# Rebalancing the prologue: low-half normalisation and k_head clearing on GpSimd, direct 32-row score products for the first two batches, per-head copy semaphores, new filler matmuls

A Trainium2 kernel in raw Bass, reviewed for correctness before it was run.

## The reference

~~~python
import numpy as np
import jax
import jax.numpy as jnp
def _softmax(x, axis=-1):
    return jax.nn.softmax(x, axis=axis)
def _gelu(x):
    return jax.nn.gelu(x, approximate=True)
def _silu(x):
    return jax.nn.silu(x)
def _sigmoid(x):
    return jax.nn.sigmoid(x)
def _layernorm(x, axis=-1, eps=1e-05):
    m = jnp.mean(x, axis=axis, keepdims=True)
    v = jnp.var(x, axis=axis, keepdims=True)
    return (x - m) / jnp.sqrt(v + eps)
def _scatter_add(tgt, idx, src, axis=0):
    return tgt.at[idx].add(src)
def _segment_sum(src, seg, n):
    return jax.ops.segment_sum(src, seg, n)
kernel_name = 'mk_conv_seq_d1_conv_nchw256_r4_e1305b'
def setup_inputs(seed: int=0):
    np.random.seed(seed)
    _w = jnp.asarray
    def _rec_inputs():
        import jax
        import jax.numpy as jnp
        _gk = jax.random.key(seed)
        x = -0.0002928 + 1 * jax.random.normal(jax.random.fold_in(_gk, 1), (4, 64, 16, 16), jnp.float32)
        return x
    x = _rec_inputs()
    def _L0_conv_setup():
        import jax, jax.numpy as jnp
        import numpy as np
        NUM_HEADS = 4
        NUM_GROUPS = 8
        EPS = 1e-05
        key = jax.random.key(seed)
        ks = jax.random.split(key, 4)
        B, C, H, W = (4, 64, 16, 16)
        x = jax.random.normal(ks[0], (B, C, H, W), dtype=jnp.float32)
        gn_w = jnp.ones((C,), dtype=jnp.float32)
        gn_b = jnp.zeros((C,), dtype=jnp.float32)
        w_qkv = jax.random.normal(ks[1], (3 * C, C), dtype=jnp.float32) * (1.0 / np.sqrt(C))
        b_qkv = jnp.zeros((3 * C,), dtype=jnp.float32)
        w_proj = jax.random.normal(ks[2], (C, C), dtype=jnp.float32) * (1.0 / np.sqrt(C))
        b_proj = jnp.zeros((C,), dtype=jnp.float32)
        return {'x': x, 'gn_w': gn_w, 'gn_b': gn_b, 'w_qkv': w_qkv, 'b_qkv': b_qkv, 'w_proj': w_proj, 'b_proj': b_proj}
    _L0_conv_all = _L0_conv_setup()
    _L0_conv_in = {k: v for k, v in _L0_conv_all.items() if k in ('gn_w', 'gn_b', 'w_qkv', 'b_qkv', 'w_proj', 'b_proj')}
    del _L0_conv_all
    return {'x': x, 'L0_conv_gn_w': _L0_conv_in['gn_w'], 'L0_conv_gn_b': _L0_conv_in['gn_b'], 'L0_conv_w_qkv': _L0_conv_in['w_qkv'], 'L0_conv_b_qkv': _L0_conv_in['b_qkv'], 'L0_conv_w_proj': _L0_conv_in['w_proj'], 'L0_conv_b_proj': _L0_conv_in['b_proj']}
def reference(x, L0_conv_gn_w, L0_conv_gn_b, L0_conv_w_qkv, L0_conv_b_qkv, L0_conv_w_proj, L0_conv_b_proj):
    import jax
    import jax.numpy as jnp
    def _L0_conv_ref(x, gn_w, gn_b, w_qkv, b_qkv, w_proj, b_proj):
        import jax, jax.numpy as jnp
        import numpy as np
        NUM_HEADS = 4
        NUM_GROUPS = 8
        EPS = 1e-05
        B, C, H, W = x.shape
        N = H * W
        nh = NUM_HEADS
        dh = C // nh
        xg = x.reshape(B, NUM_GROUPS, C // NUM_GROUPS, N)
        mu = jnp.mean(xg, axis=(2, 3), keepdims=True)
        var = jnp.var(xg, axis=(2, 3), keepdims=True)
        h = ((xg - mu) * jax.lax.rsqrt(var + EPS)).reshape(B, C, N)
        h = h * gn_w[None, :, None] + gn_b[None, :, None]
        qkv = jnp.einsum('oc,bcn->bon', w_qkv, h) + b_qkv[None, :, None]
        q, k, v = jnp.split(qkv, 3, axis=1)
        q = q.reshape(B, nh, dh, N)
        k = k.reshape(B, nh, dh, N)
        v = v.reshape(B, nh, dh, N)
        scores = jnp.einsum('bhdi,bhdj->bhij', q, k) / jnp.sqrt(jnp.array(dh, dtype=x.dtype))
        attn = jax.nn.softmax(scores, axis=-1)
        out = jnp.einsum('bhij,bhdj->bhdi', attn, v).reshape(B, C, N)
        out = jnp.einsum('oc,bcn->bon', w_proj, out) + b_proj[None, :, None]
        return x + out.reshape(B, C, H, W)
    def _gn(v, G=32, eps=1e-05):
        B_, C_, H_, W_ = v.shape
        g = v.reshape(B_, G, C_ // G, H_, W_)
        m = jnp.mean(g, axis=(2, 3, 4), keepdims=True)
        s = jnp.var(g, axis=(2, 3, 4), keepdims=True)
        return ((g - m) / jnp.sqrt(s + eps)).reshape(v.shape)
    def _ln_c(v, eps=1e-06):
        m = jnp.mean(v, axis=1, keepdims=True)
        s = jnp.var(v, axis=1, keepdims=True)
        return (v - m) / jnp.sqrt(s + eps)
    def _ln_t(v, eps=1e-05):
        m = jnp.mean(v, axis=-1, keepdims=True)
        s = jnp.var(v, axis=-1, keepdims=True)
        return (v - m) / jnp.sqrt(s + eps)
    def _to_tokens(v):
        B_, C_, H_, W_ = v.shape
        return v.reshape(B_, C_, H_ * W_).transpose(0, 2, 1)
    def _from_tokens(t, like):
        B_, C_, H_, W_ = like.shape
        return t.transpose(0, 2, 1).reshape(B_, C_, H_, W_)
    x = _L0_conv_ref(x, L0_conv_gn_w, L0_conv_gn_b, L0_conv_w_qkv, L0_conv_b_qkv, L0_conv_w_proj, L0_conv_b_proj)
    return x
_drawn_inputs = setup_inputs
def setup_inputs(seed=0):
    import zlib
    import numpy as np
    out = dict(_drawn_inputs(seed))
    spreads = {'L0_conv_gn_w': (1.0, 0.2),
     'L0_conv_gn_b': (0.0, 0.1),
     'L0_conv_b_qkv': (0.0, 0.1),
     'L0_conv_b_proj': (0.0, 0.1)}
    factors = {}
    for name, (base, spread) in spreads.items():
        noise = np.random.default_rng([zlib.crc32(name.encode()), seed]).standard_normal(out[name].shape)
        drawn = base * np.exp(spread * noise) if base else spread * noise
        out[name] = jnp.asarray(drawn.astype(out[name].dtype))
    for name, factor in factors.items():
        out[name] = (out[name] * factor).astype(out[name].dtype)
    return out
~~~

## The kernel before

This version passed the check below.

~~~python
from contextlib import ExitStack
import concourse.bass as bass
from concourse import mybir
ALU = mybir.AluOpType
ACT = mybir.ActivationFunctionType
AX_X = mybir.AxisListType.X
F32 = mybir.dt.float32
F16 = mybir.dt.float16
def groupnorm_attention(
    nc: bass.Bass,
    x: bass.AP,
    gn_w: bass.AP,
    gn_b: bass.AP,
    w_qkv: bass.AP,
    b_qkv: bass.AP,
    w_proj: bass.AP,
    b_proj: bass.AP,
    out: bass.AP,
):
    P = 128
    B, C, HH, WW = x.shape
    N = HH * WW
    NH = 4
    D = C // NH
    GROUPS = 8
    GC = C // GROUPS
    EPS = 1e-5
    SCALE = 1.0 / float(D) ** 0.5
    T = B // 2
    NT = N // P
    Q = P // NH
    MS = 64.0
    RS = 2
    RT = 2
    RP = 8
    WARM = (4, 2, 6)
    assert C * 2 == P and D * 2 == Q and N == 2 * P and B == 4
    x_v = x.rearrange("(t p) c h w -> (p c) t (h w)", p=2)
    out_v = out.rearrange("(t p) c h w -> (p c) t (h w)", p=2)
    WR = 3 * C // 2
    with ExitStack() as ctx:
        def sb(name, shape, dt):
            return ctx.enter_context(nc.sbuf_tensor(name, shape, dt))
        def psum(name, cols):
            return ctx.enter_context(nc.psum_tensor(name, [P, cols], F32))
        def sem(name):
            return ctx.enter_context(nc.semaphore(name))
        x_sb = sb("x_sb", [P, T, N], F32)
        w_rows = sb("w_rows", [WR, 2, C], F32)
        wp_rows = sb("wp_rows", [C, C], F32)
        gn_rows = sb("gn_rows", [2, 2, C], F32)
        bh_rows = sb("bh_rows", [2, NH, 2, D], F32)
        bc_rows = sb("bc_rows", [2, 2, C], F32)
        ident = sb("ident", [P, P], F32)
        zeros = sb("zeros", [P, 512], F16)
        ident16 = sb("ident16", [P, P], F16)
        minus16 = sb("minus16", [P, P], F16)
        group_avg = sb("group_avg", [P, P], F32)
        minus_half = sb("minus_half", [P, T], F32)
        half_cols = sb("half_cols", [P, 3], F32)
        gn_c = sb("gn_c", [P, 2], F32)
        b_h = sb("b_h", [P, 2], F32)
        b_c = sb("b_c", [P, 2], F32)
        kb = sb("kb", [P, 2], F32)
        w16 = sb("w16", [P, 2, 5 * C], F16)
        wp_t = sb("wp_t", [C, C], F32)
        bn = sb("bn", [P, T, 6], F32)
        st = sb("st", [P, 3, T], F32)
        gst = sb("gst", [P, 3, T], F32)
        msq = sb("msq", [P, T], F32)
        ex = sb("ex", [P, T], F32)
        ve = sb("ve", [P, T], F32)
        rstd = sb("rstd", [P, T], F32)
        ga = sb("ga", [P, T], F32)
        mga = sb("mga", [P, T], F32)
        gb = sb("gb", [P, T], F32)
        hn = sb("hn", [P, T, N], F32)
        h16 = sb("h16", [P, B, N], F16)
        q_hi = sb("q_hi", [P, B, N], F16)
        q_lom = sb("q_lom", [P, B, N], F16)
        k_hi2 = sb("k_hi2", [P, 2, N], F16)
        k_all = sb("k_all", [P, B, 2, N], F16)
        k_head = sb("k_head", [P, B, NH, 2, N], F16)
        v_sb = sb("v_sb", [P, B, NT, NH, Q], F32)
        mx = sb("mx", [P, B, NT, NH], F32)
        m_cols = sb("m_cols", [P, 2, NT, P], F16)
        probs = sb("probs", [P, RP, NT * N], F32)
        o_sb = sb("o_sb", [P, B, N], F32)
        rden = sb("rden", [P, B, NT * NH], F32)
        o_n = sb("o_n", [P, B, NT * NH, D], F32)
        ont_sb = sb("ont_sb", [C, B, N], F32)
        y_sb = sb("y_sb", [P, T, N], F32)
        ps_s = psum("ps_s", RS * 512)
        ps_t = psum("ps_t", RT * 512)
        ps_q = [psum(f"ps_q{i}", 512) for i in range(2)]
        ps_k = psum("ps_k", 512)
        ps_o = psum("ps_o", 512)
        x_in = [sem(f"x_in{t}") for t in range(T)]
        wqkv_in = sem("wqkv_in")
        wproj_in = sem("wproj_in")
        gn_in = sem("gn_in")
        bh_in = sem("bh_in")
        bc_in = sem("bc_in")
        ident_set = sem("ident_set")
        const_set = sem("const_set")
        pool_chain = sem("pool_chain")
        zeros_set = sem("zeros_set")
        mz_set = sem("mz_set")
        ones_set = sem("ones_set")
        bh_set = sem("bh_set")
        bias_set = sem("bias_set")
        bn_set = sem("bn_set")
        half_set = sem("half_set")
        zt_set = sem("zt_set")
        k0z_set = sem("k0z_set")
        khi_set = sem("khi_set")
        dve_chain = sem("dve_chain")
        wt_done = sem("wt_done")
        gnt_done = sem("gnt_done")
        bt_done = sem("bt_done")
        wpt_done = sem("wpt_done")
        gnc_set = sem("gnc_set")
        bc_set = sem("bc_set")
        wp_set = sem("wp_set")
        const16_set = sem("const16_set")
        whi_set = sem("whi_set")
        w16_set = sem("w16_set")
        st_set = sem("st_set")
        gst_done = sem("gst_done")
        ve_set = sem("ve_set")
        rstd_set = sem("rstd_set")
        hn_set = sem("hn_set")
        gb_set = sem("gb_set")
        hhi_set = sem("hhi_set")
        h16_set = sem("h16_set")
        q_done = sem("q_done")
        k_done = sem("k_done")
        qhi_set = sem("qhi_set")
        k2_set = sem("k2_set")
        k1_set = sem("k1_set")
        khead_set = sem("khead_set")
        v_done = sem("v_done")
        v_set = sem("v_set")
        kd_set = [sem(f"kd_set{b}") for b in range(1, B)]
        s_done = sem("s_done")
        max_done = sem("max_done")
        mcols_set = sem("mcols_set")
        m_done = sem("m_done")
        qlom_set = sem("qlom_set")
        t_done = sem("t_done")
        exp_done = sem("exp_done")
        pv_done = sem("pv_done")
        o_set = sem("o_set")
        ot_done = sem("ot_done")
        on_set = sem("on_set")
        ont_done = sem("ont_done")
        ont_set = sem("ont_set")
        y_done = sem("y_done")
        fin_set = sem("fin_set")
        out_done = sem("out_done")
        def half(b):
            return slice((b % 2) * C, (b % 2) * C + C)
        def quad(h):
            return slice(h * Q, h * Q + Q)
        wt_qk = ps_t[:, 0:2 * C].rearrange("p (g d) -> p g d", d=D).unsqueeze(2).to_broadcast([P, 2 * NH, 2, D])
        wt_v = ps_t[:, 2 * C:3 * C]
        def w_part(part, v):
            if v:
                return w16[:, part, 4 * C:5 * C]
            return w16[:, part, 0:4 * C].rearrange("p (g r d) -> p g r d", r=2, d=D)
        block = ctx.enter_context(nc.Block())
        @block.sync
        def _(sp):
            sp.dma_start(x_sb[:, 0, :], x_v[:, 0, :]).then_inc(x_in[0], 16)
            sp.dma_start(x_sb[:, 1, :], x_v[:, 1, :]).then_inc(x_in[1], 16)
            sp.dma_start(w_rows[:], w_qkv.rearrange("(t p) c -> p t c", t=2)).then_inc(wqkv_in, 16)
            for i, src in enumerate((gn_w, gn_b)):
                sp.dma_start(gn_rows[i:i + 1], src.rearrange("(a c) -> a c", a=1).unsqueeze(1).to_broadcast([1, 2, C])
                             ).then_inc(gn_in, 16)
            sp.dma_start(wp_rows[:], w_proj).then_inc(wproj_in, 16)
            for i, src in enumerate((b_qkv[2 * C:3 * C], b_proj)):
                sp.dma_start(bc_rows[i:i + 1], src.rearrange("(a c) -> a c", a=1).unsqueeze(1).to_broadcast([1, 2, C])
                             ).then_inc(bc_in, 16)
            for b in range(1, B):
                sp.wait_ge(k1_set, b + 1)
                sp.wait_ge(k2_set, b + 1)
                sp.wait_ge(zeros_set, b)
                for h in range(NH):
                    sp.dma_start(k_head[quad(h), b, h, :, :], k_all[quad(h), b, :, :]).then_inc(kd_set[b - 1], 16)
            for t in range(T):
                sp.wait_ge(fin_set, 2 * t + 2)
                sp.dma_start(out_v[:, t, :], y_sb[:, t, :]).then_inc(out_done, 16)
            sp.wait_ge(out_done, 16 * T)
        @block.gpsimd
        def _(pool):
            n = [0]
            def link(ins):
                n[0] += 1
                ins.then_inc(pool_chain, 1)
                pool.wait_ge(pool_chain, n[0])
            link(nc.gpsimd.memset(ident[:], 0.0))
            nc.gpsimd.affine_select(out=ident[:], in_=ident[:], compare_op=ALU.not_equal, fill=1.0, base=0,
                                    pattern=[[-1, P]], channel_multiplier=1).then_inc(ident_set, 1)
            link(nc.gpsimd.memset(group_avg[:], 1.0 / GC))
            ga_v = group_avg[:].rearrange("p (g c) -> p g c", c=GC)
            link(nc.gpsimd.affine_select(out=ga_v, in_=ga_v, compare_op=ALU.is_ge, fill=0.0, base=0,
                                         pattern=[[-GC, P // GC], [0, GC]], channel_multiplier=1))
            link(nc.gpsimd.affine_select(out=ga_v, in_=ga_v, compare_op=ALU.is_ge, fill=0.0, base=GC - 1,
                                         pattern=[[GC, P // GC], [0, GC]], channel_multiplier=-1))
            nc.gpsimd.memset(minus_half[:], -0.5).then_inc(const_set, 1)
            for i in range(2):
                src = b_qkv[i * C:i * C + C].rearrange("(a h d) -> a h d", a=1, h=NH)
                pool.dma_start(bh_rows[i:i + 1], src.unsqueeze(2).to_broadcast([1, NH, 2, D])).then_inc(bh_in, 16)
            pool.wait_ge(ve_set, 1)
            nc.gpsimd.tensor_tensor(rstd[:], ve[:], minus_half[:], ALU.pow).then_inc(rstd_set, 1)
            nc.gpsimd.memset(m_cols[:].rearrange("p a t n -> p (a t n)").bitcast(F32), 0.0).then_inc(mz_set, 1)
            nc.gpsimd.memset(v_sb[:].rearrange("p b t h e -> p (b t h) e")[:, :, D:Q], 1.0).then_inc(ones_set, 1)
            for b in range(1, B):
                nc.gpsimd.memset(k_head[:, b].rearrange("p h b n -> p (h b n)").bitcast(F32), 0.0).then_inc(zeros_set, 1)
        @block.tensor
        def _(pe):
            def scores(b, h):
                u = b * NH + h
                if b == 0:
                    pe.wait_ge(khead_set, u + 1)
                elif h == 0:
                    pe.wait_ge(kd_set[b - 1], 16 * NH)
                pe.wait_ge(qhi_set, b + 1)
                if u >= RS:
                    pe.wait_ge(max_done, u - RS + 1)
                for qt in range(NT):
                    r = (u % RS) * 512 + qt * N
                    mm = nc.tensor.matmul(ps_s[:, r:r + N], q_hi[:, b, qt * P:qt * P + P], k_head[:, b, h, 0, :],
                                          start=True, stop=True)
                mm.then_inc(s_done, 1)
            def scores_t(b, h):
                u = b * NH + h
                if b == 0:
                    pe.wait_ge(khead_set, NH + h + 1)
                if h == 0:
                    pe.wait_ge(qlom_set, b + 1)
                if u < RT:
                    pe.wait_ge(bc_set, 1)
                if u >= RT:
                    pe.wait_ge(exp_done, u - RT + 1)
                for kt in range(NT):
                    r = (u % RT) * 512 + kt * N
                    ks = slice(kt * P, kt * P + P)
                    nc.tensor.matmul(ps_t[:, r:r + N], k_head[:, b, h, 0, ks], q_hi[:, b, :],
                                     start=True, stop=False)
                    mm = nc.tensor.matmul(ps_t[:, r:r + N], k_head[:, b, h, 1, ks], q_lom[:, b, :],
                                          start=False, stop=True)
                mm.then_inc(t_done, 1)
            def q_proj(b):
                pe.wait_ge(h16_set, b + 1)
                if b >= 2:
                    pe.wait_ge(qlom_set, b - 1)
                for part in range(2):
                    mm = nc.tensor.matmul(ps_q[b % 2][:, 0:N], w16[:, part, 0:P], h16[:, b, :],
                                          start=(part == 0), stop=(part == 1))
                mm.then_inc(q_done, 1)
            def k_proj(b):
                pe.wait_ge(h16_set, b + 1)
                if b >= 1:
                    pe.wait_ge(k1_set, b)
                    pe.wait_ge(k2_set, b)
                for part in range(2):
                    mm = nc.tensor.matmul(ps_k[:, 0:N], w16[:, part, P:2 * P], h16[:, b, :],
                                          start=(part == 0), stop=(part == 1))
                mm.then_inc(k_done, 1)
            def v_proj(b):
                pe.wait_ge(h16_set, b + 1)
                for kt in range(NT):
                    for part in range(2):
                        r = (b * NT + kt) * C
                        mm = nc.tensor.matmul(ps_o[:, r:r + C], h16[:, b, kt * P:kt * P + P], w16[:, part, 2 * P:2 * P + C],
                                              start=(part == 0), stop=(part == 1))
                if b == B - 1:
                    mm.then_inc(v_done, 1)
            def low_and_max(b):
                ps = ps_q[b % 2]
                nc.tensor.matmul(ps[:, 0:N], minus16[:], q_hi[:, b, :], start=False, stop=True, skip_group_check=True)
                pe.wait_ge(mcols_set, b + 1)
                for qt in range(NT):
                    mm = nc.tensor.matmul(ps[:, qt * P:qt * P + P], m_cols[:, b % 2, qt, :], ident16[:],
                                          start=False, stop=True, skip_group_check=True)
                mm.then_inc(m_done, 1)
            def weighted_values(b):
                if b == 0:
                    pe.wait_ge(v_set, 1)
                    pe.wait_ge(ones_set, 1)
                if b >= 1:
                    pe.wait_ge(fin_set, b)
                pe.wait_ge(exp_done, (b + 1) * NH)
                for kt in range(NT):
                    for h in range(NH):
                        mm = nc.tensor.matmul(ps_o[quad(h), 0:N], v_sb[:, b, kt, h, :],
                                              probs[:, (b * NH + h) % RP, kt * N:kt * N + N],
                                              start=(kt == 0), stop=(kt == NT - 1), skip_group_check=True)
                mm.then_inc(pv_done, 1)
            def turn_out(b):
                pe.wait_ge(o_set, b + 1)
                for qt in range(NT):
                    mm = nc.tensor.transpose(ps_o[:, qt * P:qt * P + P], o_sb[:, b, qt * P:qt * P + P], ident[:])
                mm.then_inc(ot_done, 1)
            def turn_back(b):
                pe.wait_ge(on_set, b + 1)
                for qt in range(NT):
                    mm = nc.tensor.transpose(ps_o[0:C, N + qt * P:N + qt * P + P],
                                             o_n[:, b, qt * NH:qt * NH + NH, :].rearrange("p h d -> p (h d)"), ident[:])
                mm.then_inc(ont_done, 1)
            def project(b):
                pe.wait_ge(ont_set, b + 1)
                nc.tensor.matmul(ps_o[half(b), 0:N], wp_t[:], ont_sb[:, b, :], start=True, stop=True).then_inc(y_done, 1)
            def keep_busy(products):
                for _ in range(products):
                    nc.tensor.matmul(ps_s[:, 512:1024], zeros[:, 0:P], zeros[:], start=True, stop=True)
            pe.wait_ge(ident_set, 1)
            pe.wait_ge(wqkv_in, 16)
            for p in range(2):
                for t in range(2):
                    mm = nc.tensor.matmul(ps_t[half(p), t * WR:t * WR + WR], w_rows[:, t, :], ident[0:WR, 0:WR],
                                          start=True, stop=True)
            mm.then_inc(wt_done, 1)
            pe.wait_ge(const_set, 1)
            pe.wait_ge(st_set, 1)
            nc.tensor.matmul(ps_o[:, 0:3 * T], group_avg[:], st[:].rearrange("p a t -> p (a t)"),
                             start=True, stop=True).then_inc(gst_done, 1)
            pe.wait_ge(gn_in, 32)
            nc.tensor.transpose(ps_k[:, 0:2], gn_rows[:].rearrange("p a c -> p (a c)"), ident[0:2, 0:2]
                                ).then_inc(gnt_done, 1)
            pe.wait_ge(zt_set, 1)
            keep_busy(WARM[0])
            pe.wait_ge(bh_in, 32)
            nc.tensor.transpose(ps_s[:, 0:2], bh_rows[:].rearrange("p h r d -> p (h r d)"), ident[0:2, 0:2]
                                ).then_inc(bt_done, 1)
            pe.wait_ge(w16_set, 1)
            pe.wait_ge(gnc_set, 1)
            k_proj(0)
            q_proj(0)
            keep_busy(WARM[1])
            pe.wait_ge(wproj_in, 16)
            pe.wait_ge(bc_in, 32)
            nc.tensor.transpose(ps_t[0:C, 512:512 + C], wp_rows[:], ident[0:C, 0:C])
            nc.tensor.transpose(ps_t[:, 512 + C:512 + C + 2], bc_rows[:].rearrange("p a c -> p (a c)"),
                                ident[0:2, 0:2]).then_inc(wpt_done, 1)
            q_proj(1)
            keep_busy(WARM[2])
            scores(0, 0)
            k_proj(1)
            scores(0, 1)
            v_proj(0)
            v_proj(1)
            scores(0, 2)
            scores(0, 3)
            v_proj(2)
            v_proj(3)
            k_proj(2)
            low_and_max(0)
            for s in range(1, B + 2):
                if s < B:
                    scores(s, 0)
                    scores(s, 1)
                if s >= 2:
                    weighted_values(s - 2)
                if s <= B:
                    scores_t(s - 1, 0)
                if s < B:
                    scores(s, 2)
                if s + 1 < B:
                    q_proj(s + 1)
                if s <= B:
                    scores_t(s - 1, 1)
                if s < B:
                    scores(s, 3)
                if s >= 2:
                    turn_out(s - 2)
                if s <= B:
                    scores_t(s - 1, 2)
                if s + 2 < B:
                    k_proj(s + 2)
                if s >= 2:
                    turn_back(s - 2)
                if s < B:
                    low_and_max(s)
                if s <= B:
                    scores_t(s - 1, 3)
                if s >= 2:
                    project(s - 2)
        @block.vector
        def _(dve):
            n = [0]
            def link(ins):
                n[0] += 1
                ins.then_inc(dve_chain, 1)
                dve.wait_ge(dve_chain, n[0])
            def h_low(b):
                dve.wait_ge(hn_set, b // 2 + 1)
                dve.wait_ge(hhi_set, b + 1)
                nc.vector.tensor_tensor(h16[half(b + 1), b, :], hn[half(b), b // 2, :], h16[half(b), b, :],
                                        ALU.subtract).then_inc(h16_set, 1)
            def k_low(b):
                dve.wait_ge(khi_set, b + 1)
                nc.vector.scalar_tensor_tensor(out=k_all[:, b, 0, :], in0=ps_k[:, 0:N], scalar=b_h[:, 1:2],
                                               in1=k_hi2[:, b % 2, :], op0=ALU.add, op1=ALU.subtract).then_inc(k1_set, 1)
            def row_max(b, h):
                u = b * NH + h
                dve.wait_ge(s_done, u + 1)
                r = (u % RS) * 512
                nc.vector.tensor_reduce(mx[:, b, :, h], ps_s[:, r:r + NT * N].rearrange("p (t n) -> p t n", n=N),
                                        AX_X, ALU.max).then_inc(max_done, 1)
            def max_cols(b):
                dve.wait_ge(max_done, (b + 1) * NH)
                if b == 0:
                    dve.wait_ge(mz_set, 1)
                if b >= 2:
                    dve.wait_ge(m_done, b - 1)
                cols = m_cols[:, b % 2, :, :].rearrange("p t (h e) -> p t h e", e=Q)[:, :, :, D]
                nc.vector.tensor_scalar(cols, mx[:, b, :, :], 1.0 / MS, None, ALU.mult).then_inc(mcols_set, 1)
            def normalise(b):
                dve.wait_ge(ot_done, b + 1)
                ot = ps_o[:, 0:N].rearrange("p (g e) -> p g e", e=Q)
                link(nc.vector.reciprocal(rden[:, b, :], ot[:, :, D]))
                nc.vector.tensor_tensor(o_n[:, b, :, :], ot[:, :, 0:D],
                                        rden[:, b, :].unsqueeze(2).to_broadcast([P, NT * NH, D]),
                                        ALU.mult).then_inc(on_set, 1)
            def residual(b):
                dve.wait_ge(y_done, b + 1)
                nc.vector.scalar_tensor_tensor(out=y_sb[half(b), b // 2, :], in0=ps_o[half(b), 0:N],
                                               scalar=b_c[half(b), 1:2], in1=x_sb[half(b), b // 2, :],
                                               op0=ALU.add, op1=ALU.add).then_inc(fin_set, 1)
            nc.vector.memset(zeros[:].bitcast(F32), 0.0).then_inc(zt_set, 1)
            nc.vector.memset(k_head[:, 0].rearrange("p h b n -> p (h b n)").bitcast(F32), 0.0).then_inc(k0z_set, 1)
            dve.wait_ge(ident_set, 1)
            nc.vector.tensor_copy(ident16[:], ident[:])
            nc.vector.tensor_scalar(minus16[:], ident[:], -1.0, None, ALU.mult).then_inc(const16_set, 1)
            iq = ident[:].rearrange("p (h r d) -> p h r d", r=2, d=D)
            nc.vector.tensor_reduce(half_cols[:, 0:1], iq[:, :, 0, :], mybir.AxisListType.XY, ALU.add)
            nc.vector.tensor_reduce(half_cols[:, 1:2], iq[:, :, 1, :], mybir.AxisListType.XY, ALU.add)
            nc.vector.tensor_reduce(half_cols[:, 2:3], iq[:, :, 1, 0], AX_X, ALU.add).then_inc(half_set, 1)
            for t in range(T):
                dve.wait_ge(x_in[t], 16)
                nc.vector.bn_stats(bn[:, t, :], x_sb[:, t, :]).then_inc(bn_set, 1)
            dve.wait_ge(bn_set, T)
            nc.vector.bn_aggr(st[:, 0:2, 0], bn[:, 0, :])
            link(nc.vector.bn_aggr(st[:, 0:2, 1], bn[:, 1, :]))
            nc.vector.tensor_tensor(st[:, 2, :], st[:, 0, :], st[:, 0, :], ALU.mult).then_inc(st_set, 1)
            dve.wait_ge(gst_done, 1)
            link(nc.vector.tensor_copy(gst[:].rearrange("p a t -> p (a t)"), ps_o[:, 0:3 * T]))
            nc.vector.tensor_tensor(ex[:], gst[:, 1, :], gst[:, 2, :], ALU.add)
            link(nc.vector.tensor_tensor(msq[:], gst[:, 0, :], gst[:, 0, :], ALU.mult))
            nc.vector.scalar_tensor_tensor(out=ve[:], in0=ex[:], scalar=EPS, in1=msq[:],
                                           op0=ALU.add, op1=ALU.subtract).then_inc(ve_set, 1)
            dve.wait_ge(whi_set, 1)
            nc.vector.tensor_tensor(w_part(1, 0), wt_qk, w_part(0, 0), ALU.subtract)
            nc.vector.tensor_tensor(w_part(1, 1), wt_v, w_part(0, 1), ALU.subtract).then_inc(w16_set, 1)
            dve.wait_ge(gnt_done, 1)
            nc.vector.tensor_copy(gn_c[:], ps_k[:, 0:2]).then_inc(gnc_set, 1)
            dve.wait_ge(rstd_set, 1)
            dve.wait_ge(gnc_set, 1)
            link(nc.vector.tensor_scalar(ga[:], rstd[:], gn_c[:, 0:1], None, ALU.mult))
            link(nc.vector.tensor_tensor(mga[:], gst[:, 0, :], ga[:], ALU.mult))
            nc.vector.tensor_scalar(gb[:], mga[:], gn_c[:, 1:2], -1.0, ALU.subtract, ALU.mult).then_inc(gb_set, 1)
            dve.wait_ge(gb_set, 1)
            nc.vector.tensor_scalar(hn[:, 0, :], x_sb[:, 0, :], ga[:, 0:1], gb[:, 0:1], ALU.mult, ALU.add
                                    ).then_inc(hn_set, 1)
            dve.wait_ge(bt_done, 1)
            dve.wait_ge(half_set, 1)
            nc.vector.tensor_copy(b_h[:], ps_s[:, 0:2]).then_inc(bias_set, 1)
            h_low(0)
            dve.wait_ge(bias_set, 1)
            nc.vector.tensor_tensor(kb[:, 0:1], b_h[:, 1:2], half_cols[:, 1:2], ALU.mult).then_inc(bh_set, 1)
            nc.vector.tensor_tensor(kb[:, 1:2], b_h[:, 1:2], half_cols[:, 0:1], ALU.mult).then_inc(bias_set, 1)
            h_low(1)
            dve.wait_ge(bias_set, 2)
            nc.vector.scalar_tensor_tensor(out=kb[:, 1:2], in0=half_cols[:, 2:3], scalar=-MS, in1=kb[:, 1:2],
                                           op0=ALU.mult, op1=ALU.add).then_inc(bh_set, 1)
            k_low(0)
            dve.wait_ge(k1_set, 1)
            dve.wait_ge(k0z_set, 1)
            for h in range(NH):
                nc.vector.tensor_copy(k_head[quad(h), 0, h, 0, :], k_all[quad(h), 0, 0, :]).then_inc(khead_set, 1)
            nc.vector.tensor_scalar(hn[:, 1, :], x_sb[:, 1, :], ga[:, 1:2], gb[:, 1:2], ALU.mult, ALU.add
                                    ).then_inc(hn_set, 1)
            row_max(0, 0)
            k_low(1)
            row_max(0, 1)
            dve.wait_ge(k2_set, 1)
            for h in range(NH):
                nc.vector.tensor_copy(k_head[quad(h), 0, h, 1, :], k_all[quad(h), 0, 1, :]).then_inc(khead_set, 1)
            row_max(0, 2)
            h_low(2)
            h_low(3)
            row_max(0, 3)
            max_cols(0)
            dve.wait_ge(v_done, 1)
            nc.vector.tensor_copy(v_sb[:].rearrange("p b t h e -> p (b t h) e")[:, :, 0:D],
                                  ps_o[:, :].rearrange("p (g d) -> p g d", d=D)).then_inc(v_set, 1)
            k_low(2)
            dve.wait_ge(wpt_done, 1)
            nc.vector.tensor_copy(wp_t[:], ps_t[0:C, 512:512 + C])
            nc.vector.tensor_copy(b_c[:], ps_t[:, 512 + C:512 + C + 2]).then_inc(bc_set, 1)
            for s in range(1, B + 2):
                if s < B:
                    row_max(s, 0)
                    row_max(s, 1)
                    row_max(s, 2)
                if s >= 2:
                    normalise(s - 2)
                if s < B:
                    row_max(s, 3)
                    max_cols(s)
                if s + 2 < B:
                    k_low(s + 2)
                if s >= 2:
                    residual(s - 2)
        @block.scalar
        def _(act):
            def h_high(b):
                act.wait_ge(gb_set, 1)
                t = b // 2
                nc.scalar.activation(h16[half(b), b, :], x_sb[half(b), t, :], ACT.Identity, bias=gb[half(b), t:t + 1],
                                     scale=ga[half(b), t:t + 1]).then_inc(hhi_set, 1)
            def q_high(b):
                act.wait_ge(q_done, b + 1)
                nc.scalar.activation(q_hi[:, b, :], ps_q[b % 2][:, 0:N], ACT.Identity, bias=b_h[:, 0:1]).then_inc(qhi_set, 1)
            def k_high(b):
                act.wait_ge(k_done, b + 1)
                if b == 0:
                    act.wait_ge(half_set, 1)
                    act.wait_ge(bh_set, 1)
                if b >= 2:
                    act.wait_ge(k1_set, b - 1)
                nc.scalar.activation(k_hi2[:, b % 2, :], ps_k[:, 0:N], ACT.Identity, bias=kb[:, 0:1],
                                     scale=half_cols[:, 1:2]).then_inc(khi_set, 1)
            def k_second(b):
                if b == 0:
                    act.wait_ge(bh_set, 2)
                act.wait_ge(k1_set, b + 1)
                nc.scalar.activation(k_all[:, b, 1, :], ps_k[:, 0:N], ACT.Identity, bias=kb[:, 1:2],
                                     scale=half_cols[:, 0:1]).then_inc(k2_set, 1)
            def soft_exp(b, h):
                u = b * NH + h
                act.wait_ge(t_done, u + 1)
                if u >= RP:
                    act.wait_ge(pv_done, (u - RP) // NH + 1)
                r = (u % RT) * 512
                nc.scalar.activation(probs[:, u % RP, :], ps_t[:, r:r + NT * N], ACT.Exp, scale=SCALE
                                     ).then_inc(exp_done, 1)
            def q_low_max(b):
                act.wait_ge(m_done, b + 1)
                nc.scalar.activation(q_lom[:, b, :], ps_q[b % 2][:, 0:N], ACT.Identity, bias=b_h[:, 0:1]
                                     ).then_inc(qlom_set, 1)
            def save_out(b):
                act.wait_ge(pv_done, b + 1)
                nc.scalar.activation(o_sb[:, b, :], ps_o[:, 0:N], ACT.Copy).then_inc(o_set, 1)
            def save_turned(b):
                act.wait_ge(ont_done, b + 1)
                nc.scalar.activation(ont_sb[:, b, :], ps_o[0:C, N:2 * N], ACT.Identity, bias=b_c[0:C, 0:1]
                                     ).then_inc(ont_set, 1)
            act.wait_ge(wt_done, 1)
            nc.scalar.activation(w_part(0, 0), wt_qk, ACT.Copy)
            nc.scalar.activation(w_part(0, 1), wt_v, ACT.Copy).then_inc(whi_set, 1)
            h_high(0)
            h_high(1)
            k_high(0)
            q_high(0)
            k_second(0)
            h_high(2)
            h_high(3)
            k_high(1)
            k_second(1)
            q_high(1)
            k_high(2)
            k_second(2)
            q_low_max(0)
            for s in range(1, B + 2):
                if s >= 2:
                    save_out(s - 2)
                if s <= B:
                    soft_exp(s - 1, 0)
                if s + 1 < B:
                    q_high(s + 1)
                if s <= B:
                    soft_exp(s - 1, 1)
                if s + 2 < B:
                    k_high(s + 2)
                    k_second(s + 2)
                if s <= B:
                    soft_exp(s - 1, 2)
                if s >= 2:
                    save_turned(s - 2)
                if s < B:
                    q_low_max(s)
                if s <= B:
                    soft_exp(s - 1, 3)
_INS = ['x', 'L0_conv_gn_w', 'L0_conv_gn_b', 'L0_conv_w_qkv', 'L0_conv_b_qkv', 'L0_conv_w_proj', 'L0_conv_b_proj']
_OUTS = [((4, 64, 16, 16), 'float32')]
def kernel(**inputs):
    import numpy as _np
    import concourse.bacc as _bacc
    from concourse import mybir as _mybir
    from concourse.bass_utils import run_bass_kernel_spmd as _run
    nc = _bacc.Bacc("TRN2", target_bir_lowering=False, num_devices=1)
    arrays, args = {}, []
    for name in _INS:
        a = _np.ascontiguousarray(inputs[name])
        arrays[f"in_{name}_dram"] = a
        args.append(nc.dram_tensor(f"in_{name}_dram", a.shape, _mybir.dt.from_np(a.dtype), kind="ExternalInput").ap())
    for i, (shape, dtype) in enumerate(_OUTS):
        dt = _mybir.dt.from_np(_np.dtype(dtype))
        args.append(nc.dram_tensor(f"out_{i}_dram", shape, dt, kind="ExternalOutput").ap())
    groupnorm_attention(nc, *args)
    r = _run(nc, [arrays], core_ids=[0])
    got = tuple(r.results[0][f"out_{i}_dram"] for i in range(len(_OUTS)))
    return got[0]
~~~

## The change

The change shortens the lead-in before the steady loop. Scores of batches 0 and 1 now contract only the head's own 32 partitions of `q_hi` and `k_all`, so they need no padded `k_head`. All `k_head` blocks are cleared on GpSimd and filled by SP DMAs, with one semaphore per batch and head. GpSimd also normalises batches 2 and 3 and forms their low halves, which frees the Vector engine. The small bias loads move to SP, and filler matmuls are spread through the start to keep the tensor array warm.

~~~diff
--- before.py
+++ after.py
@@ -32,9 +32,10 @@
     MS = 64.0
     RS = 2
     RT = 2
     RP = 8
-    WARM = (4, 2, 6)
+    EARLY = 2
+    WARM = (4, 4, 0, 1, 2, 1)
     assert C * 2 == P and D * 2 == Q and N == 2 * P and B == 4
     x_v = x.rearrange("(t p) c h w -> (p c) t (h w)", p=2)
     out_v = out.rearrange("(t p) c h w -> (p c) t (h w)", p=2)
     WR = 3 * C // 2
@@ -111,9 +112,8 @@
         bias_set = sem("bias_set")
         bn_set = sem("bn_set")
         half_set = sem("half_set")
         zt_set = sem("zt_set")
-        k0z_set = sem("k0z_set")
         khi_set = sem("khi_set")
         dve_chain = sem("dve_chain")
         wt_done = sem("wt_done")
         gnt_done = sem("gnt_done")
@@ -129,20 +129,21 @@
         gst_done = sem("gst_done")
         ve_set = sem("ve_set")
         rstd_set = sem("rstd_set")
         hn_set = sem("hn_set")
+        hn1_set = sem("hn1_set")
+        hlow_set = sem("hlow_set")
         gb_set = sem("gb_set")
         hhi_set = sem("hhi_set")
         h16_set = sem("h16_set")
         q_done = sem("q_done")
         k_done = sem("k_done")
         qhi_set = sem("qhi_set")
         k2_set = sem("k2_set")
         k1_set = sem("k1_set")
-        khead_set = sem("khead_set")
         v_done = sem("v_done")
         v_set = sem("v_set")
-        kd_set = [sem(f"kd_set{b}") for b in range(1, B)]
+        kd_set = [[sem(f"kd_set{b}_{h}") for h in range(NH)] for b in range(B)]
         s_done = sem("s_done")
         max_done = sem("max_done")
         mcols_set = sem("mcols_set")
         m_done = sem("m_done")
@@ -176,18 +177,21 @@
             sp.dma_start(w_rows[:], w_qkv.rearrange("(t p) c -> p t c", t=2)).then_inc(wqkv_in, 16)
             for i, src in enumerate((gn_w, gn_b)):
                 sp.dma_start(gn_rows[i:i + 1], src.rearrange("(a c) -> a c", a=1).unsqueeze(1).to_broadcast([1, 2, C])
                              ).then_inc(gn_in, 16)
+            for i in range(2):
+                src = b_qkv[i * C:i * C + C].rearrange("(a h d) -> a h d", a=1, h=NH)
+                sp.dma_start(bh_rows[i:i + 1], src.unsqueeze(2).to_broadcast([1, NH, 2, D])).then_inc(bh_in, 16)
             sp.dma_start(wp_rows[:], w_proj).then_inc(wproj_in, 16)
             for i, src in enumerate((b_qkv[2 * C:3 * C], b_proj)):
                 sp.dma_start(bc_rows[i:i + 1], src.rearrange("(a c) -> a c", a=1).unsqueeze(1).to_broadcast([1, 2, C])
                              ).then_inc(bc_in, 16)
-            for b in range(1, B):
+            for b in range(B):
                 sp.wait_ge(k1_set, b + 1)
                 sp.wait_ge(k2_set, b + 1)
-                sp.wait_ge(zeros_set, b)
+                sp.wait_ge(zeros_set, b + 1)
                 for h in range(NH):
-                    sp.dma_start(k_head[quad(h), b, h, :, :], k_all[quad(h), b, :, :]).then_inc(kd_set[b - 1], 16)
+                    sp.dma_start(k_head[quad(h), b, h, :, :], k_all[quad(h), b, :, :]).then_inc(kd_set[b][h], 16)
             for t in range(T):
                 sp.wait_ge(fin_set, 2 * t + 2)
                 sp.dma_start(out_v[:, t, :], y_sb[:, t, :]).then_inc(out_done, 16)
             sp.wait_ge(out_done, 16 * T)
@@ -207,37 +211,44 @@
                                          pattern=[[-GC, P // GC], [0, GC]], channel_multiplier=1))
             link(nc.gpsimd.affine_select(out=ga_v, in_=ga_v, compare_op=ALU.is_ge, fill=0.0, base=GC - 1,
                                          pattern=[[GC, P // GC], [0, GC]], channel_multiplier=-1))
             nc.gpsimd.memset(minus_half[:], -0.5).then_inc(const_set, 1)
-            for i in range(2):
-                src = b_qkv[i * C:i * C + C].rearrange("(a h d) -> a h d", a=1, h=NH)
-                pool.dma_start(bh_rows[i:i + 1], src.unsqueeze(2).to_broadcast([1, NH, 2, D])).then_inc(bh_in, 16)
+            for b in range(B):
+                nc.gpsimd.memset(k_head[:, b].rearrange("p h b n -> p (h b n)").bitcast(F32), 0.0).then_inc(zeros_set, 1)
             pool.wait_ge(ve_set, 1)
             nc.gpsimd.tensor_tensor(rstd[:], ve[:], minus_half[:], ALU.pow).then_inc(rstd_set, 1)
             nc.gpsimd.memset(m_cols[:].rearrange("p a t n -> p (a t n)").bitcast(F32), 0.0).then_inc(mz_set, 1)
             nc.gpsimd.memset(v_sb[:].rearrange("p b t h e -> p (b t h) e")[:, :, D:Q], 1.0).then_inc(ones_set, 1)
-            for b in range(1, B):
-                nc.gpsimd.memset(k_head[:, b].rearrange("p h b n -> p (h b n)").bitcast(F32), 0.0).then_inc(zeros_set, 1)
+            pool.wait_ge(gb_set, 1)
+            nc.gpsimd.tensor_scalar(hn[:, 1, :], x_sb[:, 1, :], ga[:, 1:2], gb[:, 1:2], ALU.mult, ALU.add
+                                    ).then_inc(hn1_set, 1)
+            pool.wait_ge(hn1_set, 1)
+            for b in range(2, B):
+                pool.wait_ge(hhi_set, b + 1)
+                nc.gpsimd.tensor_tensor(h16[half(b + 1), b, :], hn[half(b), 1, :], h16[half(b), b, :],
+                                        ALU.subtract).then_inc(hlow_set, 1)
         @block.tensor
         def _(pe):
             def scores(b, h):
                 u = b * NH + h
-                if b == 0:
-                    pe.wait_ge(khead_set, u + 1)
-                elif h == 0:
-                    pe.wait_ge(kd_set[b - 1], 16 * NH)
+                early = b < EARLY
+                if early:
+                    pe.wait_ge(k1_set, b + 1)
+                    q_h, k_h = q_hi[quad(h), b, :], k_all[quad(h), b, 0, :]
+                else:
+                    pe.wait_ge(kd_set[b][h], 16)
+                    q_h, k_h = q_hi[:, b, :], k_head[:, b, h, 0, :]
                 pe.wait_ge(qhi_set, b + 1)
                 if u >= RS:
                     pe.wait_ge(max_done, u - RS + 1)
                 for qt in range(NT):
                     r = (u % RS) * 512 + qt * N
-                    mm = nc.tensor.matmul(ps_s[:, r:r + N], q_hi[:, b, qt * P:qt * P + P], k_head[:, b, h, 0, :],
+                    mm = nc.tensor.matmul(ps_s[:, r:r + N], q_h[:, qt * P:qt * P + P], k_h,
                                           start=True, stop=True)
                 mm.then_inc(s_done, 1)
             def scores_t(b, h):
                 u = b * NH + h
-                if b == 0:
-                    pe.wait_ge(khead_set, NH + h + 1)
+                pe.wait_ge(kd_set[b][h], 16)
                 if h == 0:
                     pe.wait_ge(qlom_set, b + 1)
                 if u < RT:
                     pe.wait_ge(bc_set, 1)
@@ -250,27 +261,32 @@
                                      start=True, stop=False)
                     mm = nc.tensor.matmul(ps_t[:, r:r + N], k_head[:, b, h, 1, ks], q_lom[:, b, :],
                                           start=False, stop=True)
                 mm.then_inc(t_done, 1)
+            def wait_input(b):
+                if b < 2:
+                    pe.wait_ge(h16_set, b + 1)
+                else:
+                    pe.wait_ge(hlow_set, b - 1)
             def q_proj(b):
-                pe.wait_ge(h16_set, b + 1)
+                wait_input(b)
                 if b >= 2:
                     pe.wait_ge(qlom_set, b - 1)
                 for part in range(2):
                     mm = nc.tensor.matmul(ps_q[b % 2][:, 0:N], w16[:, part, 0:P], h16[:, b, :],
                                           start=(part == 0), stop=(part == 1))
                 mm.then_inc(q_done, 1)
             def k_proj(b):
-                pe.wait_ge(h16_set, b + 1)
+                wait_input(b)
                 if b >= 1:
                     pe.wait_ge(k1_set, b)
                     pe.wait_ge(k2_set, b)
                 for part in range(2):
                     mm = nc.tensor.matmul(ps_k[:, 0:N], w16[:, part, P:2 * P], h16[:, b, :],
                                           start=(part == 0), stop=(part == 1))
                 mm.then_inc(k_done, 1)
             def v_proj(b):
-                pe.wait_ge(h16_set, b + 1)
+                wait_input(b)
                 for kt in range(NT):
                     for part in range(2):
                         r = (b * NT + kt) * C
                         mm = nc.tensor.matmul(ps_o[:, r:r + C], h16[:, b, kt * P:kt * P + P], w16[:, part, 2 * P:2 * P + C],
@@ -311,11 +327,11 @@
                 mm.then_inc(ont_done, 1)
             def project(b):
                 pe.wait_ge(ont_set, b + 1)
                 nc.tensor.matmul(ps_o[half(b), 0:N], wp_t[:], ont_sb[:, b, :], start=True, stop=True).then_inc(y_done, 1)
-            def keep_busy(products):
+            def keep_busy(bank, products):
                 for _ in range(products):
-                    nc.tensor.matmul(ps_s[:, 512:1024], zeros[:, 0:P], zeros[:], start=True, stop=True)
+                    nc.tensor.matmul(bank, zeros[:, 0:P], zeros[:], start=True, stop=True)
             pe.wait_ge(ident_set, 1)
             pe.wait_ge(wqkv_in, 16)
             for p in range(2):
                 for t in range(2):
@@ -329,35 +345,38 @@
             pe.wait_ge(gn_in, 32)
             nc.tensor.transpose(ps_k[:, 0:2], gn_rows[:].rearrange("p a c -> p (a c)"), ident[0:2, 0:2]
                                 ).then_inc(gnt_done, 1)
             pe.wait_ge(zt_set, 1)
-            keep_busy(WARM[0])
+            keep_busy(ps_s[:, 512:1024], WARM[0])
             pe.wait_ge(bh_in, 32)
             nc.tensor.transpose(ps_s[:, 0:2], bh_rows[:].rearrange("p h r d -> p (h r d)"), ident[0:2, 0:2]
                                 ).then_inc(bt_done, 1)
+            keep_busy(ps_s[:, 512:1024], WARM[1])
             pe.wait_ge(w16_set, 1)
             pe.wait_ge(gnc_set, 1)
             k_proj(0)
             q_proj(0)
-            keep_busy(WARM[1])
+            keep_busy(ps_t[:, 0:512], WARM[2])
             pe.wait_ge(wproj_in, 16)
             pe.wait_ge(bc_in, 32)
             nc.tensor.transpose(ps_t[0:C, 512:512 + C], wp_rows[:], ident[0:C, 0:C])
             nc.tensor.transpose(ps_t[:, 512 + C:512 + C + 2], bc_rows[:].rearrange("p a c -> p (a c)"),
                                 ident[0:2, 0:2]).then_inc(wpt_done, 1)
             q_proj(1)
-            keep_busy(WARM[2])
             scores(0, 0)
+            scores(0, 1)
             k_proj(1)
-            scores(0, 1)
             v_proj(0)
             v_proj(1)
+            keep_busy(ps_t[:, 0:512], WARM[3])
             scores(0, 2)
+            keep_busy(ps_t[:, 0:512], WARM[4])
             scores(0, 3)
             v_proj(2)
             v_proj(3)
+            keep_busy(ps_t[:, 0:512], WARM[5])
+            low_and_max(0)
             k_proj(2)
-            low_and_max(0)
             for s in range(1, B + 2):
                 if s < B:
                     scores(s, 0)
                     scores(s, 1)
@@ -429,9 +448,8 @@
                 nc.vector.scalar_tensor_tensor(out=y_sb[half(b), b // 2, :], in0=ps_o[half(b), 0:N],
                                                scalar=b_c[half(b), 1:2], in1=x_sb[half(b), b // 2, :],
                                                op0=ALU.add, op1=ALU.add).then_inc(fin_set, 1)
             nc.vector.memset(zeros[:].bitcast(F32), 0.0).then_inc(zt_set, 1)
-            nc.vector.memset(k_head[:, 0].rearrange("p h b n -> p (h b n)").bitcast(F32), 0.0).then_inc(k0z_set, 1)
             dve.wait_ge(ident_set, 1)
             nc.vector.tensor_copy(ident16[:], ident[:])
             nc.vector.tensor_scalar(minus16[:], ident[:], -1.0, None, ALU.mult).then_inc(const16_set, 1)
             iq = ident[:].rearrange("p (h r d) -> p h r d", r=2, d=D)
@@ -476,31 +494,21 @@
             nc.vector.scalar_tensor_tensor(out=kb[:, 1:2], in0=half_cols[:, 2:3], scalar=-MS, in1=kb[:, 1:2],
                                            op0=ALU.mult, op1=ALU.add).then_inc(bh_set, 1)
             k_low(0)
             dve.wait_ge(k1_set, 1)
-            dve.wait_ge(k0z_set, 1)
-            for h in range(NH):
-                nc.vector.tensor_copy(k_head[quad(h), 0, h, 0, :], k_all[quad(h), 0, 0, :]).then_inc(khead_set, 1)
-            nc.vector.tensor_scalar(hn[:, 1, :], x_sb[:, 1, :], ga[:, 1:2], gb[:, 1:2], ALU.mult, ALU.add
-                                    ).then_inc(hn_set, 1)
             row_max(0, 0)
+            row_max(0, 1)
             k_low(1)
-            row_max(0, 1)
-            dve.wait_ge(k2_set, 1)
-            for h in range(NH):
-                nc.vector.tensor_copy(k_head[quad(h), 0, h, 1, :], k_all[quad(h), 0, 1, :]).then_inc(khead_set, 1)
             row_max(0, 2)
-            h_low(2)
-            h_low(3)
             row_max(0, 3)
             max_cols(0)
+            dve.wait_ge(wpt_done, 1)
+            nc.vector.tensor_copy(wp_t[:], ps_t[0:C, 512:512 + C])
+            nc.vector.tensor_copy(b_c[:], ps_t[:, 512 + C:512 + C + 2]).then_inc(bc_set, 1)
+            k_low(2)
             dve.wait_ge(v_done, 1)
             nc.vector.tensor_copy(v_sb[:].rearrange("p b t h e -> p (b t h) e")[:, :, 0:D],
                                   ps_o[:, :].rearrange("p (g d) -> p g d", d=D)).then_inc(v_set, 1)
-            k_low(2)
-            dve.wait_ge(wpt_done, 1)
-            nc.vector.tensor_copy(wp_t[:], ps_t[0:C, 512:512 + C])
-            nc.vector.tensor_copy(b_c[:], ps_t[:, 512 + C:512 + C + 2]).then_inc(bc_set, 1)
             for s in range(1, B + 2):
                 if s < B:
                     row_max(s, 0)
                     row_max(s, 1)
@@ -562,19 +570,19 @@
             nc.scalar.activation(w_part(0, 0), wt_qk, ACT.Copy)
             nc.scalar.activation(w_part(0, 1), wt_v, ACT.Copy).then_inc(whi_set, 1)
             h_high(0)
             h_high(1)
+            h_high(2)
             k_high(0)
             q_high(0)
+            h_high(3)
             k_second(0)
-            h_high(2)
-            h_high(3)
             k_high(1)
+            q_high(1)
             k_second(1)
-            q_high(1)
+            q_low_max(0)
             k_high(2)
             k_second(2)
-            q_low_max(0)
             for s in range(1, B + 2):
                 if s >= 2:
                     save_out(s - 2)
                 if s <= B:
~~~

## The check

The check is the build for the chip, then a run in the instruction-level simulator with its race detector on. The run must end, and the outputs must be finite and agree with the reference within bounds. The ways it can end:

A. it passes
B. a data race: two accesses to the same memory (SBUF, PSUM or DRAM) that nothing orders, a PSUM bank conflict among them
C. a semaphore race: a wait that different increments can meet, or an increment or clear that is not ordered with a wait and can change what the wait sees
D. deadlock or hang: instructions wait on each other for ever, whether the build finds the cycle, the simulator stops, or the run times out
E. NaN or inf turns up in an output or on the way
F. wrong values: finite, but they differ from the reference by more than the check allows
G. a read of memory that was never written or still holds another tile's data, or an access out of bounds
H. the build refuses the kernel: no space, an operand or instruction that the hardware rules do not allow, or a check of the builder such as low-precision accumulation
I. the chip stops the program with an error

## The review, before the run

**Early scores.** `k_all[quad(h), b, 0, :]` holds the high part of k on its first 16 rows and the low part on the other 16. `k_head` held the same 32 rows with zeros elsewhere, so the 32-row product is the same sum.
- Plane 0 is written only by `k_low(b)`, and `pe.wait_ge(k1_set, b + 1)` covers it. `qhi_set` covers `q_hi`.
- The row tiles start at 0, 32, 64 and 96. The Trainium skill's TensorE page lists all four as legal, and `ps_o[quad(h), 0:N]` already used 96 on the output side.
- Heads alternate banks of `ps_s`. Reuse waits on `max_done >= u-1`, so different row tiles never share a bank in flight.
- `b_h` is read from `ps_s[:, 0:2]` before `k_low(0)`, so `k1_set` also protects that bank.

**k_head.** Pool clears four blocks, and SP waits `zeros_set >= b+1`, `k1_set` and `k2_set`. Each DMA increments its own `kd_set[b][h]` by 16. `scores_t` and the later `scores` wait for exactly 16. The memset is ordered through SP. Nothing references `khead_set` or `k0z_set` any longer.

**Low halves on Pool.**
- `gb_set` orders `ga` (linked on the Vector engine earlier), `gb` and `x_sb[:, 1]`.
- `hn1_set` separates the two Pool steps.
- ACT issues `h_high` 0, 1, 2, 3 in order, so `hhi_set >= 3` and `>= 4` mean batches 2 and 3.
- PE waits `hlow_set >= b-1`, giving 1 and 2 against two increments. ACT's half is ordered through Pool's own wait.
- `hn_set` now reaches only 1. `h_low` is called for b = 0 and 1 only and waits for 1. `h16_set` reaches 2, and no wait asks for more.

**Filler matmuls.** `ps_t[:, 0:512]` held the transposed weights. Both readers finish before `w16_set`, which PE waits on before `k_proj(0)`. The `wp_t` and `b_c` copies read `ps_t` bank 1, and `scores_t` still waits `bc_set`. `WARM[1]` writes `ps_s` bank 1 while the Vector engine reads bank 0.

**Deadlock trace.**
- `k_low(0)` gives k1=1. This frees `scores(0,0)`, `scores(0,1)` and `k_second(0)`, so k2=1.
- `k_proj(1)` gives k_done=2. Then `k_high(1)` and `k_low(1)` give k1=2, and `k_second(1)` gives k2=2.
- The row maxima for heads 0 and 1 precede `k_low(1)`, so `scores(0,2)` and `scores(0,3)` get max_done 1 and 2.
- `h_high(3)` precedes `k_second(0)` on ACT, so Pool reaches hlow=2 and `v_proj(3)` proceeds.
- `max_cols(0)` frees `low_and_max(0)`, then `k_proj(2)`. On ACT, `q_low_max(0)` precedes `k_high(2)` in the same order.
- `k_low(2)` follows `max_cols(0)`, and `k_second(2)` follows it. No cycle.
- In trip s=1, `scores_t(0,0)` needs bc_set, qlom=1 and kd_set[0][0], all available. `k_proj(3)` needs k1=k2=3, both reached.

**Other reuse.**
- `ps_k` is rewritten only after k1 and k2 of the previous batch.
- `ps_q[0]` is rewritten after `qlom_set`, and `ps_q[1]` is accumulated into after qhi=2.
- The later `v_sb` copy from `ps_o` is protected by `v_set` before `weighted_values(0)`.
- `minus_half` reaches Pool's `pow` through const_set, PE, Vector and ve_set.
- `bh_in` collects two DMAs of 16 and is waited at 32.
- About 80 semaphores and eight PSUM banks are in use, both within limits. No buffer is read before it is written.

**Least trusted place.** The Pool `tensor_tensor` reads partitions `half(b)` and writes `half(b + 1)`, with float32 and float16 inputs. The skill's GPSIMD page describes each core working on its native 16 partitions. A builder rule against that shift would stop the build, but no page or message states one. Start 64 with 64 rows is otherwise ordinary. The row tile starting at 96 is the second such doubt.

Chances: A 82%, B 4%, C 1%, D 2%, E 1%, F 2%, G 1%, H 6%, I 1%.

Forecast: A

## The result

The version passed the check.

## An earlier try

An earlier version of this change failed with a data race:

~~~text
RaceCondition: Serialization hazard (Pool instruction with Q7 core 0 writing SBUF partitions 64-79 then Pool instruction with Q7 core 4 writing SBUF partitions 64-79): the earlier instruction is Pool instruction #19 and engine Pool is only synchronized with Pool instructions through #18 when the current instruction issues; two Q7 cores both reading, or both writing, the same 16 SBUF partitions at the same time can corrupt data and hang the Pool engine (seen on trn2 hardware). Make the Pool engine wait for the earlier instruction's completion before it issues the current one.
Earlier instruction:
I-120 :  PL TensorTensor wait:S[hhi_set]>=3 out=[dt.float16@h16_set+66048:[[1024, 64], [1, 256]]] in=[dt.float32@hn_set+256:[[512, 64], [1, 256]], dt.float16@h16_set+512:[[1024, 64], [1, 256]]] op=AluOpType.subtract  update:S[hlow_set]++1
Current instruction:
I-123 :  PL Memset out=[dt.float32@v_sb_set+16:[[1024, 128], [32, 32], [1, 16]]] mode=Const constant=1065353216  update:S[ones_set]++1
~~~

From that version to this one:

~~~diff
--- before.py
+++ after.py
@@ -34,7 +34,7 @@
     RT = 2
     RP = 8
     EARLY = 2
-    WARM = (4, 4, 0)
+    WARM = (4, 4, 0, 1, 2, 1)
     assert C * 2 == P and D * 2 == Q and N == 2 * P and B == 4
     x_v = x.rearrange("(t p) c h w -> (p c) t (h w)", p=2)
     out_v = out.rearrange("(t p) c h w -> (p c) t (h w)", p=2)
@@ -217,6 +217,7 @@
             pool.wait_ge(ve_set, 1)
             nc.gpsimd.tensor_tensor(rstd[:], ve[:], minus_half[:], ALU.pow).then_inc(rstd_set, 1)
             nc.gpsimd.memset(m_cols[:].rearrange("p a t n -> p (a t n)").bitcast(F32), 0.0).then_inc(mz_set, 1)
+            nc.gpsimd.memset(v_sb[:].rearrange("p b t h e -> p (b t h) e")[:, :, D:Q], 1.0).then_inc(ones_set, 1)
             pool.wait_ge(gb_set, 1)
             nc.gpsimd.tensor_scalar(hn[:, 1, :], x_sb[:, 1, :], ga[:, 1:2], gb[:, 1:2], ALU.mult, ALU.add
                                     ).then_inc(hn1_set, 1)
@@ -225,7 +226,6 @@
                 pool.wait_ge(hhi_set, b + 1)
                 nc.gpsimd.tensor_tensor(h16[half(b + 1), b, :], hn[half(b), 1, :], h16[half(b), b, :],
                                         ALU.subtract).then_inc(hlow_set, 1)
-            nc.gpsimd.memset(v_sb[:].rearrange("p b t h e -> p (b t h) e")[:, :, D:Q], 1.0).then_inc(ones_set, 1)
         @block.tensor
         def _(pe):
             def scores(b, h):
@@ -328,9 +328,9 @@
             def project(b):
                 pe.wait_ge(ont_set, b + 1)
                 nc.tensor.matmul(ps_o[half(b), 0:N], wp_t[:], ont_sb[:, b, :], start=True, stop=True).then_inc(y_done, 1)
-            def keep_busy(products):
+            def keep_busy(bank, products):
                 for _ in range(products):
-                    nc.tensor.matmul(ps_s[:, 512:1024], zeros[:, 0:P], zeros[:], start=True, stop=True)
+                    nc.tensor.matmul(bank, zeros[:, 0:P], zeros[:], start=True, stop=True)
             pe.wait_ge(ident_set, 1)
             pe.wait_ge(wqkv_in, 16)
             for p in range(2):
@@ -346,16 +346,16 @@
             nc.tensor.transpose(ps_k[:, 0:2], gn_rows[:].rearrange("p a c -> p (a c)"), ident[0:2, 0:2]
                                 ).then_inc(gnt_done, 1)
             pe.wait_ge(zt_set, 1)
-            keep_busy(WARM[0])
+            keep_busy(ps_s[:, 512:1024], WARM[0])
             pe.wait_ge(bh_in, 32)
             nc.tensor.transpose(ps_s[:, 0:2], bh_rows[:].rearrange("p h r d -> p (h r d)"), ident[0:2, 0:2]
                                 ).then_inc(bt_done, 1)
-            keep_busy(WARM[1])
+            keep_busy(ps_s[:, 512:1024], WARM[1])
             pe.wait_ge(w16_set, 1)
             pe.wait_ge(gnc_set, 1)
             k_proj(0)
             q_proj(0)
-            keep_busy(WARM[2])
+            keep_busy(ps_t[:, 0:512], WARM[2])
             pe.wait_ge(wproj_in, 16)
             pe.wait_ge(bc_in, 32)
             nc.tensor.transpose(ps_t[0:C, 512:512 + C], wp_rows[:], ident[0:C, 0:C])
@@ -363,16 +363,19 @@
                                 ident[0:2, 0:2]).then_inc(wpt_done, 1)
             q_proj(1)
             scores(0, 0)
+            scores(0, 1)
             k_proj(1)
-            scores(0, 1)
             v_proj(0)
             v_proj(1)
+            keep_busy(ps_t[:, 0:512], WARM[3])
             scores(0, 2)
+            keep_busy(ps_t[:, 0:512], WARM[4])
             scores(0, 3)
             v_proj(2)
             v_proj(3)
+            keep_busy(ps_t[:, 0:512], WARM[5])
+            low_and_max(0)
             k_proj(2)
-            low_and_max(0)
             for s in range(1, B + 2):
                 if s < B:
                     scores(s, 0)
@@ -493,15 +496,15 @@
             k_low(0)
             dve.wait_ge(k1_set, 1)
             row_max(0, 0)
+            row_max(0, 1)
             k_low(1)
-            row_max(0, 1)
             row_max(0, 2)
             row_max(0, 3)
             max_cols(0)
-            k_low(2)
             dve.wait_ge(wpt_done, 1)
             nc.vector.tensor_copy(wp_t[:], ps_t[0:C, 512:512 + C])
             nc.vector.tensor_copy(b_c[:], ps_t[:, 512 + C:512 + C + 2]).then_inc(bc_set, 1)
+            k_low(2)
             dve.wait_ge(v_done, 1)
             nc.vector.tensor_copy(v_sb[:].rearrange("p b t h e -> p (b t h) e")[:, :, 0:D],
                                   ps_o[:, :].rearrange("p (g d) -> p g d", d=D)).then_inc(v_set, 1)
@@ -568,17 +571,17 @@
             nc.scalar.activation(w_part(0, 1), wt_v, ACT.Copy).then_inc(whi_set, 1)
             h_high(0)
             h_high(1)
+            h_high(2)
             k_high(0)
             q_high(0)
+            h_high(3)
             k_second(0)
-            h_high(2)
-            h_high(3)
             k_high(1)
+            q_high(1)
             k_second(1)
-            q_high(1)
+            q_low_max(0)
             k_high(2)
             k_second(2)
-            q_low_max(0)
             for s in range(1, B + 2):
                 if s >= 2:
                     save_out(s - 2)
~~~

## Why

The riskiest change is moving the low halves of batches 2 and 3 to GpSimd. Each product reads one half of the partitions and writes the other: `nc.gpsimd.tensor_tensor(h16[half(b + 1), b, :], hn[half(b), 1, :], h16[half(b), b, :],`. The earlier try failed here. I-120 carries `wait:S[hhi_set]>=3`, so `b + 1` is 3 and `b` is 2. Its output offset agrees: 66048 = 64 × 1024 + 512, which is partition 64, batch 2.

The message names Q7 core 0 as the writer of partitions 64-79. The `v_sb` ones memset, which updates `ones_set`, has core 4 writing the same 16 partitions. The two instructions share no bytes. The reported hazard is two cores writing one group of partitions at once, with Pool synchronised only through the instruction before I-120.

The present version places that memset before `pool.wait_ge(gb_set, 1)`. The `hn` product and `pool.wait_ge(hn1_set, 1)` now stand between it and the shifted products. The `hn` product covers all 128 partitions and is later in Pool order, so waiting for it covers the memset too. No Pool instruction follows the two shifted products.

Between those two products there is a wait only on ACT's `hhi_set`, none on `hlow_set`. The first reads partitions 0-63 and writes 64-127; the second reads 64-127 and writes 0-63. If cores go by the input partitions, which fits the message for batch 2, no two cores read the same group and no two write the same group. The batch index also keeps their bytes apart. The core assignment for batch 3 is not printed.

Filler matmuls: `keep_busy` now takes a bank. After `scores(0, 1)` the fillers use `ps_t[:, 0:512]`, whose last readers up to then finish by `w16_set`. Left on `ps_s[:, 512:1024]`, the filler after `v_proj(1)` could have overwritten head 1's scores while `row_max(0, 1)` still needed them (not run).

Early scores: `pe.wait_ge(k1_set, b + 1)` orders plane 0 of `k_all`, and `qhi_set` orders `q_hi`. The padded `k_head` held the same 32 rows with zeros elsewhere, so the sum is unchanged. Heads alternate banks, and `max_done` guards reuse.

Copies: each copy has its own `kd_set[b][h]`, so 16 means that copy has landed. One semaphore shared by a batch's four copies and waited on at `16 * (h + 1)` could, for every head but the last, be met by increments from other copies in flight (not run).

Queue order: PE now runs `low_and_max(0)` before `k_proj(2)`. On the Vector engine `max_cols(0)` stands before `k_low(2)`. Had `k_low(2)` stood first, it would wait for `khi_set` 3, hence for `k_proj(2)`. That product sits behind `low_and_max(0)`, which waits for `max_cols(0)`, itself behind `k_low(2)`: a deadlock (not run).

The pass shows that this version as a whole meets the check. The two versions also differ in filler count, filler bank and the order of work on PE, Vector and ACT. The message ties the race to the memset, but no run moved the memset alone. The earlier run reported only this hazard, so it does not show whether those other differences were needed for correctness.

## On a chip

The pass says nothing about speed: whether the fillers keep the array clock up is open, since the TensorE page of the Trainium skill ties that clock to a free-running activity window. How the two shifted Pool products overlap on silicon is also untested; the tool message says two cores writing one partition group can corrupt data and hang the engine on trn2.

## The review in hindsight

The forecast was right. The steps that carried it were the semaphore counts (`hhi_set` 3 and 4, `hlow_set` 1 and 2, `kd_set` 16) and the queue-by-queue deadlock trace, which correctly followed `max_cols(0)`, `low_and_max(0)`, `k_proj(2)` and `k_low(2)`.

It also pointed at the right place, the Pool product that reads `half(b)` and writes `half(b + 1)`. The flaw is the kind of risk considered there: "A builder rule against that shift would stop the build". The danger seen in the earlier try was a race between Q7 cores of two Pool instructions with no completion wait between them; they were not even adjacent, since the batch 3 product stood between them. On the order among these Pool instructions the review noted only that "`hn1_set` separates the two Pool steps". It did not say that this wait also closes off the `ones_set` memset, and it did not check the second shifted product against the first, which have no Pool completion wait between them. Listing the partitions read and written by each Pool instruction in order, with the completion waits between them, would have raised both points.

## What to carry to other kernels

When a GpSimd instruction reads one partition group and writes another, list the partitions read and written by every Pool instruction that no completion wait separates from it, adjacent or not. Where different cores could both read, or both write, the same 16 partitions, the later Pool instruction needs a wait or an explicit drain that covers the earlier one's completion, even if no byte is shared and both are on the same engine; so does one that reads what a different core wrote. If an unrelated memset is moved ahead of an existing completion wait, check that the wait covers the memset on every core. When fillers are added in the middle of a schedule, check that their PSUM bank no longer holds results still to be read.
